# Splitting block 1's softmax row-sum accumulation between the Pool and Vector engines for every head pair, with a small Pool memset ahead of each diagonal mask

A Trainium2 kernel in raw Bass, reviewed for correctness before it was run.

## The reference

~~~python
import numpy as np
import jax
import jax.numpy as jnp
def _softmax(x, axis=-1):
    return jax.nn.softmax(x, axis=axis)
def _gelu(x):
    return jax.nn.gelu(x, approximate=True)
def _silu(x):
    return jax.nn.silu(x)
def _sigmoid(x):
    return jax.nn.sigmoid(x)
def _layernorm(x, axis=-1, eps=1e-05):
    m = jnp.mean(x, axis=axis, keepdims=True)
    v = jnp.var(x, axis=axis, keepdims=True)
    return (x - m) / jnp.sqrt(v + eps)
def _scatter_add(tgt, idx, src, axis=0):
    return tgt.at[idx].add(src)
def _segment_sum(src, seg, n):
    return jax.ops.segment_sum(src, seg, n)
kernel_name = 'mk_seq_preln_d1_jaxref_r8_afb540'
def setup_inputs(seed: int=0):
    np.random.seed(seed)
    _w = jnp.asarray
    def _L0_attn_setup():
        import jax, jax.numpy as jnp
        import numpy as np
        DIM = 128
        HEADS = 16
        HEAD_DIM = 64
        key = jax.random.key(seed)
        ks = jax.random.split(key, 6)
        inner = HEADS * HEAD_DIM
        s = 0.02
        return {'x': jax.random.normal(ks[0], (2, 256, DIM), dtype=jnp.float32), 'Wq': jax.random.normal(ks[1], (DIM, inner), dtype=jnp.float32) * s, 'Wk': jax.random.normal(ks[2], (DIM, inner), dtype=jnp.float32) * s, 'Wv': jax.random.normal(ks[3], (DIM, inner), dtype=jnp.float32) * s, 'Wo': jax.random.normal(ks[4], (inner, DIM), dtype=jnp.float32) * s, 'bo': jax.random.normal(ks[5], (DIM,), dtype=jnp.float32) * s}
    _L0_attn_in = _L0_attn_setup()
    def _L0_ffn_setup():
        import jax, jax.numpy as jnp
        import numpy as np
        B, S, D_IN, D_OUT = (16, 512, 128, 128)
        ACT_BITS = 8
        QB = float(2 ** (ACT_BITS - 1) - 1)
        key = jax.random.key(seed)
        k1, k2, k3 = jax.random.split(key, 3)
        x = jax.random.normal(k1, (B, S, D_IN), dtype=jnp.float32)
        ternary_weight = jax.random.randint(k2, (D_OUT, D_IN), 0, 3, dtype=jnp.int32)
        bias = jax.random.normal(k3, (D_OUT,), dtype=jnp.float32)
        act_scale = (jnp.max(jnp.abs(x)) / QB).astype(jnp.float32)
        return {'x': x, 'ternary_weight': ternary_weight, 'bias': bias, 'act_scale': act_scale}
    _L0_ffn_in = _L0_ffn_setup()
    _d = {'L0_attn_x': _L0_attn_in['x'], 'L0_attn_Wq': _L0_attn_in['Wq'], 'L0_attn_Wk': _L0_attn_in['Wk'], 'L0_attn_Wv': _L0_attn_in['Wv'], 'L0_attn_Wo': _L0_attn_in['Wo'], 'L0_attn_bo': _L0_attn_in['bo'], 'L0_ffn_ternary_weight': _L0_ffn_in['ternary_weight'], 'L0_ffn_bias': _L0_ffn_in['bias'], 'L0_ffn_act_scale': _L0_ffn_in['act_scale']}
    _x0 = _d['L0_attn_x']
    _d['L0_attn_x'] = jax.random.normal(jax.random.fold_in(jax.random.key(seed), 1), (1, 2048, 128), dtype=_x0.dtype)
    del _x0
    return _d
def reference(L0_attn_x, L0_attn_Wq, L0_attn_Wk, L0_attn_Wv, L0_attn_Wo, L0_attn_bo, L0_ffn_ternary_weight, L0_ffn_bias, L0_ffn_act_scale):
    def _L0_attn_ref(x, Wq, Wk, Wv, Wo, bo):
        import jax, jax.numpy as jnp
        import numpy as np
        DIM = 128
        HEADS = 16
        HEAD_DIM = 64
        N, S, _ = x.shape
        scale = 1.0 / np.sqrt(HEAD_DIM).astype(np.float32)
        q = (x @ Wq).reshape(N, S, HEADS, HEAD_DIM).transpose(0, 2, 1, 3)
        k = (x @ Wk).reshape(N, S, HEADS, HEAD_DIM).transpose(0, 2, 1, 3)
        v = (x @ Wv).reshape(N, S, HEADS, HEAD_DIM).transpose(0, 2, 1, 3)
        logits = jnp.einsum('nhid,nhjd->nhij', q, k) * scale
        causal = 1000000000.0 * (jnp.tril(jnp.ones((S, S), dtype=logits.dtype)) - 1.0)
        logits = logits + causal[None, None, :, :]
        attn = jax.nn.softmax(logits, axis=-1)
        out = jnp.einsum('nhij,nhjd->nhid', attn, v)
        out = out.transpose(0, 2, 1, 3).reshape(N, S, HEADS * HEAD_DIM)
        return out @ Wo + bo
    def _L0_ffn_ref(x, ternary_weight, bias, act_scale):
        import jax, jax.numpy as jnp
        import numpy as np
        B, S, D_IN, D_OUT = (16, 512, 128, 128)
        ACT_BITS = 8
        QB = float(2 ** (ACT_BITS - 1) - 1)
        scale = jnp.maximum(act_scale, 1e-05)
        x_int = jnp.clip(jnp.round(x / scale), -QB, QB)
        x_dq = jnp.nan_to_num(x_int * scale, nan=0.0, posinf=10000.0, neginf=-10000.0)
        w = ternary_weight.astype(jnp.float32) - 1.0
        return jnp.einsum('bsi,oi->bso', x_dq, w) + bias
    x = L0_attn_x
    x = x + _L0_attn_ref(_layernorm(x, axis=-1), L0_attn_Wq, L0_attn_Wk, L0_attn_Wv, L0_attn_Wo, L0_attn_bo)
    x = x + _L0_ffn_ref(_layernorm(x, axis=-1), L0_ffn_ternary_weight, L0_ffn_bias, L0_ffn_act_scale)
    return x
_drawn_inputs = setup_inputs
def setup_inputs(seed=0):
    import zlib
    import numpy as np
    out = dict(_drawn_inputs(seed))
    spreads = {}
    factors = {'L0_attn_Wq': 8.0,
     'L0_attn_Wk': 8.0,
     'L0_attn_Wv': 4.546,
     'L0_attn_Wo': 4.562,
     'L0_attn_bo': 3.103}
    for name, (base, spread) in spreads.items():
        noise = np.random.default_rng([zlib.crc32(name.encode()), seed]).standard_normal(out[name].shape)
        drawn = base * np.exp(spread * noise) if base else spread * noise
        out[name] = jnp.asarray(drawn.astype(out[name].dtype))
    for name, factor in factors.items():
        out[name] = (out[name] * factor).astype(out[name].dtype)
    return out
~~~

## The kernel before

This version passed the check below.

Parts that the change does not touch are left out, as marked.

~~~python
from contextlib import ExitStack
import numpy as np
import concourse.bass as bass
from concourse import mybir
F32 = mybir.dt.float32
F32R = mybir.dt.float32r
I32 = mybir.dt.int32
ALU = mybir.AluOpType
ACT = mybir.ActivationFunctionType
AX = mybir.AxisListType
P = 128
SEQ, DIM = 2048, 128
HEADS, HEAD = 16, 64
PAIRS = HEADS // 2
BLOCK = 512
BLOCKS = SEQ // BLOCK
TILES = SEQ // P
PER_BLOCK = BLOCK // P
UNITS = sum(PER_BLOCK * (b + 1) for b in range(BLOCKS))
ITEMS = 2 * UNITS
AHEAD = 44
RING = 5
FIRST = 8
SMALLEST_N = 256
MASKED = -1e30
LOWEST = -3e38
SCALE = 1.0 / 8.0
EPS = 1e-5
QB = 127.0
ROUND = 1.5 * 2.0 ** 23
HI, LO = 0, 1
A, B = 0, 1
UNIT = [(b, j) for b in range(BLOCKS) for j in range(PER_BLOCK * (b + 1))]
ITEM = [(b, h, r, ch) for b in range(BLOCKS) for h in (A, B) for r in range(PER_BLOCK) for ch in range(b + 1)]
UNIT0 = [UNIT.index((b, 0)) for b in range(BLOCKS)]
ITEM_END = [max(k for k, it in enumerate(ITEM) if it[0] == b) + 1 for b in range(BLOCKS)]
EVENTS = {
    2: ("sum", -1, 3), 5: ("out", -1, 3), 6: ("sum", 0, 0), 7: ("shift", 0, 2), 9: ("out", 0, 0),
    14: ("sum", 0, 1), 17: ("out", 0, 1), 19: ("shift", 0, 3), 26: ("sum", 0, 2), 29: ("out", 0, 2),
    25: ("shift", 1, 0), 31: ("shift", 1, 1),
    8: ("k", 1, 0), 10: ("q", 1, 0), 11: ("k", 1, 1), 13: ("q", 1, 1), 16: ("k", 1, 2), 18: ("q", 1, 2),
    22: ("k", 1, 3), 24: ("q", 1, 3),
    15: ("v", 1, 0), 20: ("v", 1, 1), 23: ("v", 1, 2), 27: ("v", 1, 3), 28: ("v", 1, 4), 30: ("v", 1, 5),
    32: ("v", 1, 6), 34: ("v", 1, 7),
}
LAST_EVENTS = {
    11: ("yturn", 0, 0), 16: ("qturn", 0, 0), 18: ("prod", 0, 0),
    20: ("yturn", 0, 1), 25: ("qturn", 0, 1), 27: ("prod", 0, 1),
    31: ("yturn", 0, 2), 37: ("qturn", 0, 2), 38: ("prod", 0, 2),
    46: ("yturn", 0, 3), 50: ("qturn", 0, 3), 51: ("prod", 0, 3),
}
PER_PAIR = {"k": BLOCKS, "q": BLOCKS, "v": TILES // 4, "shift": BLOCKS, "sum": BLOCKS, "out": BLOCKS,
            "yturn": 0, "qturn": 0, "prod": 0}
EVENT_KINDS = tuple(PER_PAIR)
BEFORE = [
# ... lines 56 to 63 left out
    ("unit", 5), ("v", 5), ("items", 40, 44), ("v", 6), ("items", 44, 48),
    ("unit", 6), ("v", 7), ("items", 48, 54), ("sum", 0), ("items", 54, 57), ("end", "sum", 0),
    ("unit", 7), ("items", 57, 60), ("shift", 2),
]
class Pair:
    def __init__(self, off, i=None):
        self.off, self.i = off, i
    def __add__(self, n):
        return Pair(self.off + n, self.i)
    @property
    def parity(self):
        return self.off % 2
    @property
    def exists(self):
        return self.off >= 0 and (self.i is not None or self.off < PAIRS)
    @property
    def is_last(self):
        return self.i is None and self.off == PAIRS - 1
    @property
    def index(self):
        return self.off if self.i is None else self.i * 2 + self.off
    def count(self, per_pair, c):
        least = per_pair * self.off + c
        if self.i is None:
            return least if least > 0 else None
        assert least > 0, (per_pair, self.off, c)
        return self.i * (2 * per_pair) + least
def wait(eng, sem, value):
    if value is not None:
        eng.wait_ge(sem, value)
def at_step(pair, s):
    return (pair + 1, s - UNITS) if s >= UNITS else (pair, s)
def events_at(pair, s):
    now, u = at_step(pair, s)
    if u in EVENTS:
        kind, rel, arg = EVENTS[u]
        if (now + rel).exists and not (kind == "v" and (now + rel).parity):
            return [(kind, now + rel, arg)]
    if pair.is_last and s in LAST_EVENTS:
        kind, rel, arg = LAST_EVENTS[s]
        return [(kind, pair, arg)]
    return []
def items_at(pair, s):
    now, u = at_step(pair, s)
    found = []
    for k in (2 * u + AHEAD, 2 * u + AHEAD + 1):
        of, k = (now + 1, k - ITEMS) if k >= ITEMS else (now, k)
        if of.exists:
            found.append((of, k))
    return found
def first_column(b, j):
    return P * max(0, j - PER_BLOCK * b)
def build(nc, x, wq, wk, wv, wo, bo, tw, fbias, ascale, out):
    with ExitStack() as ctx:
        def sb(name, shape, dt=F32):
            return ctx.enter_context(nc.sbuf_tensor(name, shape, dt))
        def ps(name, shape):
            return ctx.enter_context(nc.psum_tensor(name, shape, F32))
        def sem(name):
            return ctx.enter_context(nc.semaphore(name))
# ... lines 124 to 126 left out
        w_raw = sb("w_raw", [P, 4, P])
        w_split = sb("w_split", [P, 2, 4, P], F32R)
        wo_sb = [sb(f"wo_{i}", [P, DIM]) for i in range(2)]
        kx = [[sb(f"kx_{i}{h}", [P, SEQ], F32R) for h in "ab"] for i in range(2)]
        ky = [[sb(f"ky_{i}{h}", [P, SEQ], F32R) for h in "ab"] for i in range(2)]
        qx = [[sb(f"qx_{i}{h}", [P, SEQ], F32R) for h in "ab"] for i in range(2)]
        qy = [[sb(f"qy_{i}{h}", [P, BLOCK], F32R) for h in "ab"] for i in range(2)]
        v_sb = [sb(f"v_{i}", [P, TILES, 2 * HEAD]) for i in range(2)]
        probs = [sb(f"probs_{i}", [P, 2, BLOCK]) for i in range(RING)]
        acc = [sb(f"acc_{i}", [P, 2, BLOCK]) for i in range(2)]
        part_max = sb("part_max", [P, BLOCKS, 2 * PER_BLOCK, BLOCKS + 1])
        row_max = [sb(f"row_max_{i}", [P, 2 * PER_BLOCK]) for i in range(2)]
        shift = [sb(f"shift_{i}", [2 * PER_BLOCK, P], F32R) for i in range(2)]
        junk = [sb(f"junk_{i}", [P, P]) for i in range(2)]
        o_raw = sb("o_raw", [P, BLOCK])
        o_norm = sb("o_norm", [P, BLOCK])
        rec = sb("rec", [P, BLOCK // 32])
        recip = sb("recip", [P, BLOCK])
        yT = sb("yT", [P, SEQ])
        ident = sb("ident", [P, P])
        mask_qk = sb("mask_qk", [P, P])
        ones = sb("ones", [P, HEAD])
        stats = sb("stats", [P, TILES, 6])
        mean_var = sb("mean_var", [P, TILES, 2])
        root = sb("root", [P, TILES])
        inv = sb("inv", [P, TILES])
        fix = sb("fix", [P, TILES])
        columns = sb("columns", [P, 7])
        eps, bo_sb, scale_sb, scale_used, per_scale, carrier, warm = (columns[:, n:n + 1] for n in range(7))
        fbias_sb = sb("fbias_sb", [P, DIM])
        tw_i = o_raw[:, 0:P].bitcast(I32)
        tw_f = o_norm[:, 0:P]
        twT = sb("twT", [P, P])
        st_ps = [ps(f"st_{i}", [P, 2, BLOCK]) for i in range(2)]
        max_ps = [ps(f"max_{i}", [P, BLOCK]) for i in range(2)]
        o_ps = ps("o_ps", [P, BLOCK])
        misc = ps("misc", [P, BLOCK])
        x_in = [sem(f"x_in{c}") for c in range(BLOCKS)]
        small_in = sem("small_in")
        wraw_in = sem("wraw_in")
        v_moved = sem("v_moved")
        wo_in = [sem(f"wo_in{i}") for i in range(2)]
        w_done = sem("w_done")
        w_hi = sem("w_hi")
        consts = sem("consts")
        dconsts = sem("dconsts")
        chain = sem("chain")
        root_done = sem("root_done")
        xn_done = sem("xn_done")
        xt_turned = sem("xt_turned")
        xhi_done = sem("xhi_done")
        xlo_done = sem("xlo_done")
        var_done = sem("var_done")
        rec_done = sem("rec_done")
        spread_done = sem("spread_done")
        quant_done = sem("quant_done")
        filled = {k: sem(f"filled_{k}") for k in PER_PAIR}
        drained = {k: sem(f"drained_{k}") for k in PER_PAIR}
        hi_done = {k: sem(f"{k}_hi_done") for k in "kq"}
        k_twice = [sem(f"k_twice{c}") for c in range(BLOCKS)]
        qy_in = [sem(f"qy_in{i}") for i in range(2)]
        max_made = sem("max_made")
        max_taken = sem("max_taken")
        row_max_done = sem("row_max_done")
        scores_done = sem("scores_done")
        probs_done = sem("probs_done")
        diagonal_done = sem("diagonal_done")
        values_done = sem("values_done")
        acc_dve = sem("acc_dve")
        acc_shared = sem("acc_shared")
        acc_pool = sem("acc_pool")
        o_copied = sem("o_copied")
        o_scaled = sem("o_scaled")
        twt_turned = sem("twt_turned")
        twt_done = sem("twt_done")
        tw_done = sem("tw_done")
        out_done = sem("out_done")
        pool_chain = sem("pool_chain")
        unclipped, clipped, quant, quantT = (
            v_sb[0].rearrange("p t c -> p (t c)")[:, BLOCK * n:BLOCK * (n + 1)] for n in range(4))
        ACC_POOL = [PER_BLOCK * (b + 1) - 1 if b else 0 for b in range(BLOCKS)]
        ACC_POOL0 = [sum(ACC_POOL[:b]) for b in range(BLOCKS)]
        ACC_POOL_PAIR = sum(ACC_POOL)
        QY_DMAS = 16 * (2 + 2 * PER_BLOCK)
        def is_shared(pair, b):
            return pair.is_last and b == BLOCKS - 1
        def acc_ready(eng, pair, b):
            if is_shared(pair, b):
                wait(eng, acc_shared, ACC_POOL[b])
            if b == 0:
                wait(eng, acc_dve, pair.count(PER_BLOCK, PER_BLOCK))
            else:
                wait(eng, acc_pool, pair.count(ACC_POOL_PAIR, ACC_POOL0[b] + ACC_POOL[b]))
        def wait_probs(eng, pair, u):
            b, j = UNIT[u]
            if j < PER_BLOCK * b:
                wait(eng, probs_done, pair.count(UNITS, u + 1))
            else:
                wait(eng, diagonal_done, pair.count(TILES, j + 1))
        def probs_summed(eng, pair, u):
            b, j = UNIT[u]
            if is_shared(pair, b):
                wait(eng, acc_shared, max(j, 1))
            if b == 0:
                wait(eng, acc_dve, pair.count(PER_BLOCK, j + 1))
            else:
                wait(eng, acc_pool, pair.count(ACC_POOL_PAIR, ACC_POOL0[b] + max(j, 1)))
        def normalise(eng, ts):
            for t in ts:
                ins = eng.tensor_scalar(xn[:, t, :], x_sb[:, t, :], mean_var[:, t, 0:1], inv[:, t:t + 1],
                                        ALU.subtract, ALU.mult)
            return ins
        def unit_before(pair, u, n):
            return (pair, u - n) if u >= n else (pair + -1, u - n + UNITS)
        def prev_event(pair, s):
            for t in range(s - 1, s - 1 - UNITS, -1):
                got = events_at(pair, t) if t >= 0 else events_at(pair + -1, t + UNITS)
                if got:
                    return got[0]
        def before_prev(n):
            for e in reversed(BEFORE[:n]):
                if e[0] in EVENT_KINDS:
                    return e[0], Pair(0), e[1]
        block = ctx.enter_context(nc.Block())
        def all_steps(eng, step):
            with eng.Fori(0, PAIRS // 2 - 1) as i:
                for off in range(2):
                    for s in range(FIRST, FIRST + UNITS):
                        step(Pair(off, i), s)
            for s in range(FIRST, FIRST + UNITS):
                step(Pair(PAIRS - 2), s)
            for s in range(FIRST, max(LAST_EVENTS) + 2):
                step(Pair(PAIRS - 1), s)
        @block.sync
        def _(sp):
# ... lines 262 to 297 left out
            for c in range(BLOCKS):
                ts = slice(PER_BLOCK * c, PER_BLOCK * (c + 1))
                sp.dma_start(x_sb[:, ts, :], x_dram[:, ts, :]).then_inc(x_in[c], 16)
                if c == 0:
                    load_qkv(Pair(0))
            sp.dma_start(bo_sb[:, :], bo.rearrange("(p o) -> p o", o=1)).then_inc(small_in, 16)
            sp.dma_start(fbias_sb[:, :], fbias.rearrange("(o d) -> o d", o=1).to_broadcast((P, DIM))).then_inc(small_in, 16)
            sp.dma_start(scale_sb[:, :], ascale.to_broadcast((P, 1))).then_inc(small_in, 16)
            sp.dma_start(tw_i[:, :], tw).then_inc(small_in, 16)
            load_wo(Pair(0))
            for e in BEFORE:
                if e[0] == "k":
                    double_k(Pair(0), e[1])
                    if e[1] == 0:
                        load_qkv(Pair(1))
                elif e[0] == "shift":
                    sp.wait_ge(consts, 3 + e[1] % 2)
                    fill_qy(Pair(0), e[1])
            def step(pair, s):
                now, u = at_step(pair, s)
                for kind, of, arg in events_at(pair, s):
# ... lines 319 to 322 left out
                    if kind == "k":
                        double_k(of, arg)
                        if arg == 0:
                            load_wo(of)
                            if (of + 1).exists:
                                load_qkv(of + 1)
                    elif kind == "shift" and not (arg == 1):
# ... lines 330 to 338 left out
        def _(pe):
            def project(kind, pair, c):
# ... lines 341 to 346 left out
                pe.matmul(misc[:, :], w_split[:, LO, n, :], xT[HI][:, at], start=False, stop=True
                          ).then_inc(filled[kind], 1)
            def project_v(pair, n):
                if n == 0:
                    wait(pe, w_done, pair.count(1, 1))
                for half in range(2):
# ... lines 353 to 357 left out
                    mm = pe.matmul(to, xT[LO][:, at], w_hi2, start=False, stop=True, skip_group_check=True)
                mm.then_inc(filled["v"], 1)
            def event(kind, pair, arg, before):
                if before:
# ... lines 362 to 366 left out
                elif kind == "shift":
                    wait(pe, row_max_done, pair.count(BLOCKS, arg + 1))
                    pe.transpose(misc[0:2 * PER_BLOCK, 0:P], row_max[arg % 2][:, :], ident[:, :]
                                 ).then_inc(filled["shift"], 1)
                elif kind == "sum":
                    acc_ready(pe, pair, arg)
                    pe.matmul(misc[0:HEAD, :], ones[:, :], acc[arg % 2][:, A, :], start=True, stop=True)
                    pe.matmul(misc[HEAD:P, :], ones[:, :], acc[arg % 2][:, B, :], start=True, stop=True
                              ).then_inc(filled["sum"], 1)
                elif kind == "out":
                    wait(pe, o_scaled, pair.count(BLOCKS, arg + 1))
                    if arg == 0:
                        wait(pe, wo_in[pair.parity], wo_loads(pair))
                    pe.matmul(misc[:, :], wo_sb[pair.parity][:, :], o_norm[:, :], start=True, stop=True
                              ).then_inc(filled["out"], 1)
                elif kind == "yturn":
                    pe.wait_ge(drained["out"], BLOCKS * (PAIRS - 1) + arg + 1)
                    for r in range(PER_BLOCK):
                        mm = pe.transpose(misc[:, P * r:P * (r + 1)],
                                          yT[:, BLOCK * arg + P * r:BLOCK * arg + P * (r + 1)], ident[:, :])
                    mm.then_inc(filled[kind], 1)
                elif kind == "qturn":
                    pe.wait_ge(quant_done, arg + 1)
                    for r in range(PER_BLOCK):
                        mm = pe.transpose(misc[:, P * r:P * (r + 1)], quant[:, P * r:P * (r + 1)], ident[:, :])
                    mm.then_inc(filled[kind], 1)
                elif kind == "prod":
                    pe.wait_ge(twt_done, 1)
                    for r in range(PER_BLOCK):
                        mm = pe.matmul(misc[:, P * r:P * (r + 1)], quantT[:, P * r:P * (r + 1)], twT[:, :],
                                       start=True, stop=True, skip_group_check=True)
                    mm.then_inc(filled[kind], 1)
            def wo_loads(pair):
                n = pair.off // 2 + 1
# ... lines 401 to 446 left out
            for n, e in enumerate(BEFORE):
# ... lines 448 to 470 left out
                if e == ("turn", BLOCKS - 1):
                    pe.wait_ge(tw_done, 1)
                    pe.wait_ge(max_taken, max([e[2] for e in BEFORE[:n] if e[0] == "items"]))
                    pe.transpose(max_ps[0][:, 0:P], tw_f[:, :], ident[:, :]).then_inc(twt_turned, 1)
                    pe.wait_ge(twt_done, 1)
# ... lines 476 to 489 left out
        def _(act):
            def event(kind, pair, arg):
                at = slice(BLOCK * arg, BLOCK * (arg + 1))
                if kind in ("k", "q"):
                    wait(act, filled[kind], pair.count(BLOCKS, arg + 1))
                    to = (kx if kind == "k" else qx)[pair.parity]
                    act.copy(to[A][0:HEAD, at], misc[0:HEAD, :]).then_inc(hi_done[kind], 1)
                    act.copy(to[B][HEAD:P, at], misc[HEAD:P, :]).then_inc(hi_done[kind], 1)
                elif kind == "v":
                    wait(act, filled["v"], pair.count(TILES // 4, arg + 1))
                    tiles = slice(2 * arg, 2 * arg + 2)
                    both = misc.rearrange("p (t n c) -> p t n c", t=2, n=2)
# ... lines 502 to 504 left out
                elif kind == "shift":
                    wait(act, qy_in[arg % 2], pair.count(2 * QY_DMAS, (arg // 2) * QY_DMAS))
                    wait(act, filled["shift"], pair.count(BLOCKS, arg + 1))
                    act.mul(shift[arg % 2][:, :], misc[0:2 * PER_BLOCK, 0:P], -1.0).then_inc(drained["shift"], 1)
                elif kind == "qturn":
                    act.wait_ge(filled["qturn"], arg + 1)
                    act.copy(quantT[:, :], misc[:, :]).then_inc(drained["qturn"], 1)
            def take_root(ts, n):
# ... lines 513 to 538 left out
            for e in BEFORE:
# ... lines 540 to 545 left out
                elif e[0] == "unit":
                    unit(Pair(0), e[1])
                elif e[0] in EVENT_KINDS:
                    event(e[0], Pair(0), e[1])
                if e == ("turn", 3):
                    act.wait_ge(twt_turned, 1)
                    act.copy(twT[:, :], max_ps[0][:, 0:P]).then_inc(twt_done, 1)
            def step(pair, s):
                now, u = at_step(pair, s)
                unit(now, u)
                if pair.is_last:
                    for kind, of, arg in events_at(pair, s - 2):
                        if kind == "yturn":
# ... lines 559 to 563 left out
        def _(dve):
            def event(kind, pair, arg):
# ... lines 566 to 575 left out
                elif kind == "out":
                    wait(dve, filled["out"], pair.count(BLOCKS, arg + 1))
                    if pair.is_last:
                        dve.scalar_tensor_tensor(out=yT[:, at], in0=misc[:, :], scalar=bo_sb[:, :], in1=yT[:, at],
                                                 op0=ALU.add, op1=ALU.add).then_inc(drained["out"], 1)
                    else:
# ... lines 582 to 584 left out
                elif kind == "prod":
                    ts = slice(PER_BLOCK * arg, PER_BLOCK * (arg + 1))
                    dve.wait_ge(filled["prod"], arg + 1)
                    dve.tensor_tensor(xn[:, ts, :], misc.rearrange("p (t d) -> p t d", d=DIM), x_sb[:, ts, :],
                                      ALU.add).then_inc(drained["prod"], 1)
            def turn_sums(pair, b):
                wait(dve, filled["sum"], pair.count(BLOCKS, b + 1))
                dve.transpose(recip[:, :], misc[:, :]).then_inc(drained["sum"], 1)
            def invert_sums(pair, b):
                wait(dve, drained["sum"], pair.count(BLOCKS, b + 1))
                dve.reciprocal(rec[:, :], recip[:, 0:BLOCK:32]).then_inc(rec_done, 1)
            def spread_sums(pair, b):
# ... lines 597 to 599 left out
            def divide(pair, b):
                wait(dve, spread_done, pair.count(BLOCKS, b + 1))
                wait(dve, o_copied, pair.count(BLOCKS, b + 1))
                wait(dve, filled["out"], pair.count(BLOCKS, b))
                dve.tensor_tensor(o_norm[:, :], o_raw[:, :], recip[:, :], ALU.mult).then_inc(o_scaled, 1)
            def item(pair, k):
# ... lines 606 to 608 left out
                if ch < b:
                    dve.tensor_reduce(part_max[:, b, row, ch:ch + 1], max_ps[k % 2][:, :], AX.X, ALU.max
                                      ).then_inc(max_taken, 1)
                else:
                    wait(dve, max_taken, pair.count(ITEMS, k - 1))
                    if r:
                        dve.tensor_reduce(part_max[:, b, row, b:b + 1], max_ps[k % 2][:, 0:P * r], AX.X, ALU.max)
                    else:
                        dve.memset(carrier[:, :], 0.0)
                    dve.tensor_tensor_reduce(out=junk[row % 2][:, :], in0=max_ps[k % 2][:, P * r:P * (r + 1)],
                                             in1=mask_qk[:, :], scale=1.0, scalar=LOWEST, op0=ALU.add, op1=ALU.max,
                                             accum_out=part_max[:, b, row, b + 1:b + 2]).then_inc(max_taken, 1)
                if k + 1 == ITEM_END[b]:
                    wait(dve, max_taken, pair.count(ITEMS, k + 1))
                    wait(dve, filled["shift"], pair.count(BLOCKS, b - 1))
                    dve.tensor_reduce(row_max[b % 2][:, :], part_max[:, b, :, 0:b + 2], AX.X, ALU.max
                                      ).then_inc(row_max_done, 1)
            def add_up(pair, u):
                b, j = UNIT[u]
                c0 = first_column(b, j)
                wait_probs(dve, pair, u)
                if j == 0:
                    wait(dve, filled["sum"], pair.count(BLOCKS, -1))
                    dve.tensor_copy(acc[0][:, :, :], probs[u % RING][:, :, :]).then_inc(acc_dve, 1)
                else:
                    wait(dve, acc_dve, pair.count(PER_BLOCK, j))
                    dve.tensor_tensor(acc[0][:, :, c0:BLOCK], acc[0][:, :, c0:BLOCK], probs[u % RING][:, :, c0:BLOCK],
                                      ALU.add).then_inc(acc_dve, 1)
            def add_up_shared(u):
                b, j = UNIT[u]
                if j == 0:
                    return
                c0 = first_column(b, j)
                to = acc[b % 2][:, B, :]
                wait_probs(dve, Pair(PAIRS - 1), u)
                if j == 1:
                    dve.wait_ge(filled["sum"], BLOCKS * (PAIRS - 1) + b - 1)
                    dve.tensor_tensor(to, probs[(u - 1) % RING][:, B, :], probs[u % RING][:, B, :],
                                      ALU.add).then_inc(acc_shared, 1)
                else:
                    dve.wait_ge(acc_shared, j - 1)
                    dve.tensor_tensor(to[:, c0:BLOCK], to[:, c0:BLOCK], probs[u % RING][:, B, c0:BLOCK],
                                      ALU.add).then_inc(acc_shared, 1)
            def split_weights(pair):
                wait(dve, wraw_in, pair.count(40, 40 if pair.parity else 48))
                wait(dve, filled["q"], pair.count(BLOCKS, 0))
                if not pair.parity:
                    wait(dve, filled["v"], pair.count(TILES // 4, 0))
                n = slice(0, 2) if pair.parity else slice(0, 4)
                dve.tensor_copy(w_split[:, HI, n, :], w_raw[:, n, :]).then_inc(w_hi, 1)
                wait(dve, w_hi, pair.count(1, 1))
                dve.tensor_tensor(w_split[:, LO, n, :], w_raw[:, n, :], w_split[:, HI, n, :].bitcast(F32),
                                  ALU.subtract).then_inc(w_done, 1)
            def unit(now, u):
                if now.exists and 1 <= u <= PER_BLOCK:
                    add_up(now, u - 1)
                of, v = unit_before(now, u, 1)
                if is_shared(of, UNIT[v][0]):
                    add_up_shared(v)
                if u == FIRST - 1 and (now + 1).exists and now.exists:
                    split_weights(now + 1)
            steps = [0]
            def link(ins):
                steps[0] += 1
                ins.then_inc(chain, 1)
                dve.wait_ge(chain, steps[0])
            def measure(ts):
                for t in ts:
                    ins = dve.bn_stats(stats[:, t, :], x_sb[:, t, :])
                link(ins)
                for t in ts:
                    ins = dve.bn_aggr(mean_var[:, t, :], stats[:, t, :])
                ins.then_inc(var_done, 1)
            def invert_roots(tiles, n):
                ts = slice(tiles.start, tiles.stop)
                dve.wait_ge(var_done, n)
                dve.wait_ge(root_done, n)
                link(dve.reciprocal(inv[:, ts], root[:, ts]))
                link(dve.scalar_tensor_tensor(out=fix[:, ts], in0=mean_var[:, ts, 1], scalar=EPS, in1=inv[:, ts],
                                              op0=ALU.add, op1=ALU.mult))
                link(dve.scalar_tensor_tensor(out=fix[:, ts], in0=fix[:, ts], scalar=0.25, in1=root[:, ts],
                                              op0=ALU.mult, op1=ALU.add))
                link(dve.reciprocal(inv[:, ts], fix[:, ts]))
            def block_tiles(b):
                return range(PER_BLOCK * b, PER_BLOCK * (b + 1))
            def add_attention(b):
                ts = block_tiles(b)
                x2 = x_sb[:, ts.start:ts.stop, :]
                dve.wait_ge(filled["yturn"], b + 1)
                dve.tensor_tensor(x2, misc.rearrange("p (t d) -> p t d", d=DIM), x2, ALU.add
                                  ).then_inc(drained["yturn"], 1)
                dve.wait_ge(drained["yturn"], b + 1)
                measure(ts)
            def normalise_again(b):
                ts = block_tiles(b)
                dve.wait_ge(filled["qturn"], b) if b else None
                dve.memset(quant[:, :], 0.0)
                invert_roots(ts, 2 + b + 1)
                link(normalise(dve, ts))
            def quantise(b):
                ts = block_tiles(b)
                xq = xn[:, ts.start:ts.stop, :].rearrange("p t d -> p (t d)")
                link(dve.tensor_scalar(xq, xq, per_scale[:, :], ROUND, ALU.mult, ALU.add))
                dve.tensor_scalar(unclipped[:, :], xq, ROUND, scale_used[:, :], ALU.subtract, ALU.mult)
                link(dve.tensor_scalar(clipped[:, :], xq, ROUND, QB, ALU.subtract, ALU.min))
                number = unclipped[:, :].bitcast(I32)
                dve.tensor_tensor(number, unclipped[:, :], unclipped[:, :], ALU.is_equal)
                link(dve.tensor_scalar(clipped[:, :], clipped[:, :], -QB, scale_used[:, :], ALU.max, ALU.mult))
                link(dve.tensor_scalar(clipped[:, :], clipped[:, :], 1e4, -1e4, ALU.min, ALU.max))
                dve.copy_predicated(quant[:, :], number, clipped[:, :]).then_inc(quant_done, 1)
                x2 = x_sb[:, ts.start:ts.stop, :]
                bias = fbias_sb[:, :].rearrange("p (o d) -> p o d", o=1).to_broadcast((P, PER_BLOCK, DIM))
                link(dve.tensor_tensor(x2, x2, bias, ALU.add))
            dve.memset(eps[:, :], EPS / 4)
            dve.memset(ones[:, :], 1.0)
            link(dve.memset(part_max[:, :, :, :], LOWEST))
            dve.memset(carrier[:, :], 0.0).then_inc(dconsts, 1)
            for e in BEFORE:
                if e[0] == "ln" and e[1] == 0:
                    dve.wait_ge(x_in[0], 16)
                    measure(range(PER_BLOCK))
                    invert_roots(range(PER_BLOCK), 1)
                    normalise(dve, range(PER_BLOCK)).then_inc(xn_done, 1)
                    split_weights(Pair(0))
                elif e[0] == "ln":
                    for c in range(1, BLOCKS):
                        dve.wait_ge(x_in[c], 16)
                    measure(range(PER_BLOCK, TILES))
                    invert_roots(range(PER_BLOCK, TILES), 2)
                    link(dve.memset(carrier[:, :], 0.0))
                    dve.memset(carrier[:, :], 0.0).then_inc(dconsts, 1)
                elif e[0] == "turn":
                    at = slice(BLOCK * e[1], BLOCK * (e[1] + 1))
# ... lines 742 to 744 left out
                elif e[0] == "items":
                    dve.wait_ge(consts, 2)
                    for k in range(e[1], e[2]):
                        item(Pair(0), k)
                elif e[0] == "end" and e[1] == "sum":
                    for part in (turn_sums, invert_sums, spread_sums, divide):
                        part(Pair(0), e[2])
                elif e[0] == "end":
                    event(e[1], Pair(0), e[2])
                elif e[0] == "unit":
                    unit(Pair(0), e[1])
            dve.wait_ge(small_in, 16 * 4)
            dve.wait_ge(tw_done, 1)
            link(dve.reciprocal(per_scale[:, :], scale_used[:, :]))
            dve.wait_ge(consts, 5)
            def step(pair, s):
                now, u = at_step(pair, s)
                sums = []
                for kind, of, arg in events_at(pair, s - 1) if s > FIRST else ():
                    if kind == "sum":
                        sums = [(of, arg)]
                    else:
# ... lines 767 to 779 left out
                for b in sums:
                    divide(*b)
                if pair.is_last:
                    for kind, of, arg in events_at(pair, s - 3):
                        if kind == "yturn":
# ... lines 785 to 790 left out
        def _(pool):
# ... lines 792 to 804 left out
            pool.wait_ge(small_in, 16 * 4)
            link(pool.tensor_scalar(scale_used[:, :], scale_sb[:, :], 1e-5, None, ALU.max))
            link(pool.tensor_copy(tw_f[:, :], tw_i[:, :]))
            pool.tensor_scalar(tw_f[:, :], tw_f[:, :], -1.0, None, ALU.add).then_inc(tw_done, 1)
            pool.wait_ge(tw_done, 1)
            def constant_rows(i):
                link(pool.memset(qy[i][A][HEAD:P, :].bitcast(F32), 0.0))
                link(pool.memset(qy[i][B][0:HEAD, :].bitcast(F32), 0.0))
                link(pool.memset(ky[i][A][HEAD:P, :].bitcast(F32), 1.0))
                pool.memset(ky[i][B][0:HEAD, :].bitcast(F32), 1.0).then_inc(consts, 1)
            for c in range(1, BLOCKS):
                pool.wait_ge(dconsts, 2)
                normalise(pool, range(PER_BLOCK * c, PER_BLOCK * (c + 1))).then_inc(xn_done, 1)
                pool.wait_ge(xn_done, c + 1)
                if c == 1:
                    constant_rows(0)
                    pool.wait_ge(consts, 3)
            constant_rows(1)
            pool.wait_ge(consts, 4)
            pool.memset(yT[:, :], 0.0).then_inc(consts, 1)
            pool.wait_ge(consts, 5)
            def mask_diagonal(pair, u):
                b, j = UNIT[u]
                if j < PER_BLOCK * b:
                    return
                tile = probs[u % RING][:, :, first_column(b, j):first_column(b, j) + P]
                wait(pool, probs_done, pair.count(UNITS, u + 1))
                pool.affine_select(out=tile, in_=tile, compare_op=ALU.is_ge, fill=0.0, base=0,
                                   pattern=[[0, 2], [1, P]], channel_multiplier=-1).then_inc(diagonal_done, 1)
            def add_up(pair, u):
                b, j = UNIT[u]
                if b == 0 or j == 0:
                    return
                c0 = first_column(b, j)
                n = ACC_POOL0[b] + j
                wait_probs(pool, pair, u)
                heads = slice(A, B) if is_shared(pair, b) else slice(A, B + 1)
                to = acc[b % 2][:, heads, :]
                if j == 1:
                    wait(pool, filled["sum"], pair.count(BLOCKS, b - 1))
                    pool.tensor_tensor(to, probs[(u - 1) % RING][:, heads, :], probs[u % RING][:, heads, :],
                                       ALU.add).then_inc(acc_pool, 1)
                else:
                    wait(pool, acc_pool, pair.count(ACC_POOL_PAIR, n - 1))
                    pool.tensor_tensor(to[:, :, c0:BLOCK], to[:, :, c0:BLOCK], probs[u % RING][:, heads, c0:BLOCK],
                                       ALU.add).then_inc(acc_pool, 1)
            for e in BEFORE:
                if e[0] == "unit":
                    mask_diagonal(Pair(0), e[1])
                    add_up(Pair(0), e[1])
            def step(pair, s):
                now, u = at_step(pair, s)
                if now.exists:
                    mask_diagonal(now, u)
                    add_up(now, u)
            all_steps(pool, step)
_INS = ["L0_attn_x", "L0_attn_Wq", "L0_attn_Wk", "L0_attn_Wv", "L0_attn_Wo", "L0_attn_bo",
        "L0_ffn_ternary_weight", "L0_ffn_bias", "L0_ffn_act_scale"]
def kernel(**inputs):
# ... lines 864 to 867 left out
    for name in _INS:
# ... lines 869 to 872 left out
        args.append(nc.dram_tensor(f"in_{name}", a.shape, mybir.dt.from_np(a.dtype), kind="ExternalInput").ap())
    args.append(nc.dram_tensor("out", (1, SEQ, DIM), F32, kind="ExternalOutput").ap())
    build(nc, *args)
    return run_bass_kernel_spmd(nc, [arrays], core_ids=[0]).results[0]["out"]
~~~

## The change

The probability sums of blocks 1 to 3 run on Pool, and only the last pair's block 3 was split so that the Vector engine added head B. This version introduces `SHARED = {1}`, so block 1 is split the same way in every pair, and `shared_count` turns the waits on `acc_shared` into running counts over pairs and blocks. Pool keeps head A of the shared blocks and the Vector engine adds head B one unit behind. A one-column `pool_carrier` memset now takes the `probs_done` wait ahead of each `affine_select`, as `carrier` does before the Vector engine's `tensor_tensor_reduce`.

~~~diff
--- before.py
+++ after.py
@@ -20,8 +20,9 @@
 ITEMS = 2 * UNITS
 AHEAD = 44
 RING = 5
 FIRST = 8
+SHARED = {1}
 SMALLEST_N = 256
 MASKED = -1e30
 LOWEST = -3e38
 SCALE = 1.0 / 8.0
@@ -150,10 +151,11 @@
         mean_var = sb("mean_var", [P, TILES, 2])
         root = sb("root", [P, TILES])
         inv = sb("inv", [P, TILES])
         fix = sb("fix", [P, TILES])
-        columns = sb("columns", [P, 7])
-        eps, bo_sb, scale_sb, scale_used, per_scale, carrier, warm = (columns[:, n:n + 1] for n in range(7))
+        columns = sb("columns", [P, 8])
+        eps, bo_sb, scale_sb, scale_used, per_scale, carrier, pool_carrier, warm = (
+            columns[:, n:n + 1] for n in range(8))
         fbias_sb = sb("fbias_sb", [P, DIM])
         tw_i = o_raw[:, 0:P].bitcast(I32)
         tw_f = o_norm[:, 0:P]
         twT = sb("twT", [P, P])
@@ -208,12 +210,15 @@
         ACC_POOL0 = [sum(ACC_POOL[:b]) for b in range(BLOCKS)]
         ACC_POOL_PAIR = sum(ACC_POOL)
         QY_DMAS = 16 * (2 + 2 * PER_BLOCK)
         def is_shared(pair, b):
-            return pair.is_last and b == BLOCKS - 1
+            return b in SHARED or (pair.is_last and b == BLOCKS - 1)
+        def shared_count(pair, b, n):
+            blocks = [c for c in sorted(SHARED) if c < b]
+            return pair.count(sum(ACC_POOL[c] for c in SHARED), sum(ACC_POOL[c] for c in blocks) + n)
         def acc_ready(eng, pair, b):
             if is_shared(pair, b):
-                wait(eng, acc_shared, ACC_POOL[b])
+                wait(eng, acc_shared, shared_count(pair, b, ACC_POOL[b]))
             if b == 0:
                 wait(eng, acc_dve, pair.count(PER_BLOCK, PER_BLOCK))
             else:
                 wait(eng, acc_pool, pair.count(ACC_POOL_PAIR, ACC_POOL0[b] + ACC_POOL[b]))
@@ -225,9 +230,9 @@
                 wait(eng, diagonal_done, pair.count(TILES, j + 1))
         def probs_summed(eng, pair, u):
             b, j = UNIT[u]
             if is_shared(pair, b):
-                wait(eng, acc_shared, max(j, 1))
+                wait(eng, acc_shared, shared_count(pair, b, max(j, 1)))
             if b == 0:
                 wait(eng, acc_dve, pair.count(PER_BLOCK, j + 1))
             else:
                 wait(eng, acc_pool, pair.count(ACC_POOL_PAIR, ACC_POOL0[b] + max(j, 1)))
@@ -633,21 +638,21 @@
                 else:
                     wait(dve, acc_dve, pair.count(PER_BLOCK, j))
                     dve.tensor_tensor(acc[0][:, :, c0:BLOCK], acc[0][:, :, c0:BLOCK], probs[u % RING][:, :, c0:BLOCK],
                                       ALU.add).then_inc(acc_dve, 1)
-            def add_up_shared(u):
+            def add_up_shared(pair, u):
                 b, j = UNIT[u]
                 if j == 0:
                     return
                 c0 = first_column(b, j)
                 to = acc[b % 2][:, B, :]
-                wait_probs(dve, Pair(PAIRS - 1), u)
+                wait_probs(dve, pair, u)
                 if j == 1:
-                    dve.wait_ge(filled["sum"], BLOCKS * (PAIRS - 1) + b - 1)
+                    wait(dve, filled["sum"], pair.count(BLOCKS, b - 1))
                     dve.tensor_tensor(to, probs[(u - 1) % RING][:, B, :], probs[u % RING][:, B, :],
                                       ALU.add).then_inc(acc_shared, 1)
                 else:
-                    dve.wait_ge(acc_shared, j - 1)
+                    wait(dve, acc_shared, shared_count(pair, b, j - 1))
                     dve.tensor_tensor(to[:, c0:BLOCK], to[:, c0:BLOCK], probs[u % RING][:, B, c0:BLOCK],
                                       ALU.add).then_inc(acc_shared, 1)
             def split_weights(pair):
                 wait(dve, wraw_in, pair.count(40, 40 if pair.parity else 48))
@@ -662,10 +667,10 @@
             def unit(now, u):
                 if now.exists and 1 <= u <= PER_BLOCK:
                     add_up(now, u - 1)
                 of, v = unit_before(now, u, 1)
-                if is_shared(of, UNIT[v][0]):
-                    add_up_shared(v)
+                if of.exists and is_shared(of, UNIT[v][0]):
+                    add_up_shared(of, v)
                 if u == FIRST - 1 and (now + 1).exists and now.exists:
                     split_weights(now + 1)
             steps = [0]
             def link(ins):
@@ -828,8 +833,9 @@
                 if j < PER_BLOCK * b:
                     return
                 tile = probs[u % RING][:, :, first_column(b, j):first_column(b, j) + P]
                 wait(pool, probs_done, pair.count(UNITS, u + 1))
+                pool.memset(pool_carrier, 0.0)
                 pool.affine_select(out=tile, in_=tile, compare_op=ALU.is_ge, fill=0.0, base=0,
                                    pattern=[[0, 2], [1, P]], channel_multiplier=-1).then_inc(diagonal_done, 1)
             def add_up(pair, u):
                 b, j = UNIT[u]
~~~

## The check

The check is the build for the chip, then a run in the instruction-level simulator with its race detector on. The run must end, and the outputs must be finite and agree with the reference within bounds. The ways it can end:

A. it passes
B. a data race: two accesses to the same memory (SBUF, PSUM or DRAM) that nothing orders, a PSUM bank conflict among them
C. a semaphore race: a wait that different increments can meet, or an increment or clear that is not ordered with a wait and can change what the wait sees
D. deadlock or hang: instructions wait on each other for ever, whether the build finds the cycle, the simulator stops, or the run times out
E. NaN or inf turns up in an output or on the way
F. wrong values: finite, but they differ from the reference by more than the check allows
G. a read of memory that was never written or still holds another tile's data, or an access out of bounds
H. the build refuses the kernel: no space, an operand or instruction that the hardware rules do not allow, or a check of the builder such as low-precision accumulation
I. the chip stops the program with an error

## The review, before the run

**Counts on `acc_shared`.** `ACC_POOL[1]` is 7, so `shared_count` gives 7·pair + n for block 1. `add_up_shared` increments once for each j = 1..7, which is 7 per pair. For the last pair's block 3, `blocks` is [1], giving 49 + 7 + n, or 71 at n = 15. The increments total 8·7 + 15 = 71. All come from DVE in program order.

**Loop forms of `count`.** The assertion needs `least > 0`. `pair.count(BLOCKS, b - 1)` with b = 1 has c = 0, so off must be at least 1. The j = 1 add is v = 5, issued at u = 6. In the loop that is s = 46, where `now` is `pair + 1`, so off is 1 or 2. In the prelude, `Pair(0)` gives None, meaning no wait. Safe.

**Ends of the walk.** The last pair runs to s = 52, where `now` is Pair(8) and v reaches block 1. `of.exists` stops those calls. Unit 39 is still added at s = 40 through Pair(7). Safe.

**`acc[1]`.** Pool writes head A and DVE writes head B, which are disjoint bytes. DVE's first write waits for the previous pair's block 3 sum (4·pair). Pool's block 3 waits for the block 1 sum, and PE issued that only after `acc_ready` saw both semaphores. Safe.

**`probs` ring.** DVE waits on `probs_done` for j < 4 and on `diagonal_done` otherwise. The j = 1 add reads units 4 and 5 after count 6. Reuse by ACT goes through `probs_summed`, which now includes the shared count; j = 0 maps to 1. Columns below `c0` are never read. Safe.

**Deadlock.** DVE at step u needs unit u−1. The same lag already holds for block 0 and for the last block 3. The block 1 sum is issued at u = 14, after DVE's last add at u = 12. No cycle found.

**Space, shapes, numerics.** `columns` grows by 4 bytes per partition. `slice(A, B)` already worked on Pool. The sums are still fp32 adds. Safe.

**`pool_carrier`: the place that deserves the least trust.** Every diagonal unit now runs `pool.memset(pool_carrier, 0.0)` on the same column. Two consecutive memsets are a write after a write on Pool.

In blocks 1 to 3, `add_up` follows the mask and waits on `diagonal_done` for that unit. Pool's earlier memset is therefore known complete before the next one.

In block 0, `add_up` returns at once: `if b == 0 or j == 0: return`. The Pool stream for units 0..3 is then only: wait `probs_done` ≥ u+1, memset, `affine_select`, repeated.

That wait counts ACT's exponentials. The exponential of unit 1 does not depend on Pool's work on unit 0: the ring has five slots, so reuse links only units five apart. PE's scores can at most follow the values of earlier units, which would not order adjacent memsets. No visible semaphore orders the memset of unit 0 before that of unit 1, nor 1 before 2, nor 2 before 3. This happens in every pair.

On silicon, each core rewrites its own partitions with the same zero, so the value is harmless. The Trainium skill's GPSIMD Engine Reference says that completion does not hold back the next Pool instruction, so program order alone is no proof of completion.

The older code treats same-engine rewrites as needing a wait. `junk` is never read, yet it has two buffers and a `wait(dve, max_taken, pair.count(ITEMS, k - 1))` that covers its rewrite. The adjacent memsets of `carrier` are separated by `link(...)`. No unguarded rewrite of SBUF on one engine is visible in the version that passed. If the detector demands order here, it stops at block 0 in the prelude, on `pool_carrier`.

The doubt left is whether the detector accepts Pool program order for a write after a write. A Pool self-wait on `diagonal_done`, or a separate column per unit with ordered reuse, would remove it.

Chances: A 0.35, B 0.53, C 0.03, D 0.04, E 0.01, F 0.01, G 0.01, H 0.01, I 0.01.

Forecast: B.

## The result

The version failed with a data race.

~~~text
RaceCondition: Single-core race (core 0)
WRITE(columns) without proper synchronization with prior op WRITE(columns) which is Pool instruction #34, but this WRITE is only synchronized with Pool instructions through #33.
Prior Instruction I-7215 :  PL Memset wait:S[probs_done]>=1 out=[dt.float32@columns_set+6:[[8, 128], [1, 1]]] mode=Const constant=0 
Current Instruction I-7218 :  PL Memset wait:S[probs_done]>=2 out=[dt.float32@columns_set+6:[[8, 128], [1, 1]]] mode=Const constant=0 
~~~

## The repair

A later version passed the same check. Against the failing version:

~~~diff
--- before.py
+++ after.py
@@ -828,19 +828,20 @@
             pool.wait_ge(consts, 4)
             pool.memset(yT[:, :], 0.0).then_inc(consts, 1)
             pool.wait_ge(consts, 5)
             def mask_diagonal(pair, u):
                 b, j = UNIT[u]
                 if j < PER_BLOCK * b:
                     return
                 tile = probs[u % RING][:, :, first_column(b, j):first_column(b, j) + P]
                 wait(pool, probs_done, pair.count(UNITS, u + 1))
-                pool.memset(pool_carrier, 0.0)
+                wait(pool, diagonal_done, pair.count(TILES, j))
+                pool.tensor_tensor(pool_carrier, eps, eps, ALU.add)
                 pool.affine_select(out=tile, in_=tile, compare_op=ALU.is_ge, fill=0.0, base=0,
                                    pattern=[[0, 2], [1, P]], channel_multiplier=-1).then_inc(diagonal_done, 1)
             def add_up(pair, u):
                 b, j = UNIT[u]
                 if b == 0 or j == 0:
                     return
                 c0 = first_column(b, j)
                 n = ACC_POOL0[b] + j
                 wait_probs(pool, pair, u)
~~~

## Why

**The fault.** The added line `pool.memset(pool_carrier, 0.0)` writes the same one-column slice, `columns[:, 6:7]`, at every diagonal unit. It carries no `then_inc`, and the only wait in front of it is `wait(pool, probs_done, pair.count(UNITS, u + 1))`. That semaphore counts finished probability units. It says nothing about whether Pool's own previous memset has completed.

**How the message arises.** For `Pair(0)` the wait value is `u + 1`. The prior instruction shows `wait:S[probs_done]>=1`, which is unit 0. The current one shows `wait:S[probs_done]>=2`, which is unit 1. Both write `columns_set+6`.

In code order, Pool ends its setup with `pool.wait_ge(consts, 5)`, the wait for its own memset of `yT`. It then takes unit 0: the memset (#34), then the `affine_select` that increments `diagonal_done`. For block 0, `add_up` returns at `if b == 0 or j == 0: return`, so Pool waits on nothing of its own. Next comes unit 1's memset.

The last Pool completion that Pool has observed is therefore the one before #34, which agrees with "only synchronized with Pool instructions through #33". That #33 is the `yT` memset follows from the printed order. It cannot be counted out, because earlier Pool lines are left out.

**Where else.** As far as the printed lines show (those of PE and ACT are partly left out), the same gap stands between units 1 and 2 and between units 2 and 3, in every pair. It does not stand later in a pair:

- Unit 8's memset is covered, because `add_up` at unit 6 waits on `acc_pool` for the add at unit 5, a Pool instruction after unit 3's memset.
- From unit 8 on, `add_up` waits on `diagonal_done` for the unit just masked.

**The repair.** The line that removes the race is `wait(pool, diagonal_done, pair.count(TILES, j))`. `TILES` is 16 and j runs over 0..15 on the diagonals of a pair. Before diagonal j, Pool thus waits for all earlier `affine_select`s, 16 per earlier pair plus j.

Each `affine_select` follows its unit's write of `pool_carrier` on Pool, so its completion covers that write. For unit 1 the value is 1, met by the instruction right after #34. For `Pair(0)` with j = 0 the count is 0, so no wait is emitted, and there is no earlier write to order. In the loop form the smallest value is 4 (off 0, unit 8), so the assertion in `count` holds.

This is real order and not merely a quieter check. The later write cannot start before the earlier one is known to be finished.

**What has nothing to do with it.** Replacing the memset with `pool.tensor_tensor(pool_carrier, eps, eps, ALU.add)` still writes the same column. By the message, it would leave the two writes unordered without the new wait (not run). Its read of `eps` is safe: in the printed lines DVE writes that column once, before its `dconsts` increments, and Pool waited for `dconsts` 2 earlier.

The row-sum split itself (`SHARED`, `shared_count`, `add_up_shared`) is unchanged between the failing and the passing version, so it did not cause the failure.

**Not settled.** The two repair lines were only run together. Keeping the memset and adding only the wait is the smaller repair the evidence supports (not run). Why the operation was changed as well is not shown.

## On a chip

Nothing shown points to harm on a chip: both writes store the same zero, and the diff gives the new name `pool_carrier` no reader. The Trainium skill's GPSIMD Engine Reference adds that each Q7 core serves its own fixed partitions and moves on to the next instruction only after its share of the current one, so the two writes to any one partition come in order from one core. The objection is the checker's, resting on the code and that page; no chip run is shown.

## The review in hindsight

The review was right on the letter, the buffer and the place: unit 0 before unit 1, in the prelude, on `pool_carrier`. The step that decided it was splitting the diagonal units by block. It saw that `if b == 0 or j == 0: return` leaves Pool without any self-wait in block 0, while from block 1 on `add_up` waits on `diagonal_done`. It also saw that `probs_done` does not depend on Pool's earlier memset. The first remedy it named, a Pool self-wait on `diagonal_done`, is the line in the repair that removes the race.

Two steps were thin. The passage from unit 3 to unit 8 was not closed: "In blocks 1 to 3, `add_up` follows the mask" does not cover it, because units 4 to 7 have no mask. The `acc_pool` wait at unit 6 closes it.

On the remaining doubt about Pool program order, the examples it took from the older code were DVE's (`junk`, `carrier`). Pool's own stream had nearer signs, such as `wait(pool, acc_pool, pair.count(ACC_POOL_PAIR, n - 1))` before each add that rewrites `to`, though that wait orders a read as well.

## What to carry to other kernels

When an instruction that writes a scratch location is added to a repeated step, look for what orders that write after the same write one step earlier, even if both are on one engine and store the same value. A wait on another engine's progress does not by itself supply that order, unless that progress depends on the earlier write; here a wait for a later instruction of the same engine supplied it. Walk every variant of the step, early returns included, because a self-wait present in most steps can be missing in the first few.
